# Two-layer graph attention network with layer norms and MLP blocks

A Trainium2 kernel in raw Bass, and a series of changes to it. Each change is traced through the code, then its result is given.

`setup` loads the edge lists and node features, transposes the source indices through the tensor engine and stores them as int32 in `src_t`. `project_nodes` normalises tiles of 128 nodes, projects them, and has the sync engine store one row per node to `tables[0]`: for each head 128 features, a 1.0 and an attention term. `edge_pass` then has GPSIMD gather rows of `tables[layer]` by the indices in `src_t` while the other engines score edges and accumulate into nodes; every layer but the last writes `tables[layer + 1]`. Inside a phase, counted semaphores order producers and consumers, and DMA completions are counted in 16s. Each phase ends in `end_phase`, which clears the semaphores and runs a barrier over all engines.

## The inputs

The reference program's inputs, by name, type and shape:

~~~text
x: float32 [3125, 128]
src: int32 [100000]
dst: int32 [100000]
L0_gnn_ln1_g: float32 [2, 128]
L0_gnn_ln1_b: float32 [2, 128]
L0_gnn_Wl: float32 [2, 128, 256]
L0_gnn_bl: float32 [2, 256]
L0_gnn_Wr: float32 [2, 128, 256]
L0_gnn_br: float32 [2, 256]
L0_gnn_att: float32 [2, 2, 128]
L0_gnn_gat_b: float32 [2, 256]
L0_gnn_proj_W: float32 [2, 256, 128]
L0_gnn_proj_b: float32 [2, 128]
L0_gnn_ln2_g: float32 [2, 128]
L0_gnn_ln2_b: float32 [2, 128]
L0_gnn_W1: float32 [2, 128, 512]
L0_gnn_b1: float32 [2, 512]
L0_gnn_W2: float32 [2, 512, 128]
L0_gnn_b2: float32 [2, 128]
~~~

## The kernel

This version passes the check below. Parts that the changes do not touch are left out, as marked.

~~~python
from contextlib import ExitStack
import concourse.bass as bass
from concourse import mybir
F32 = mybir.dt.float32
BF16 = mybir.dt.bfloat16
I32 = mybir.dt.int32
I16 = mybir.dt.int16
ALU = mybir.AluOpType
ACT = mybir.ActivationFunctionType
AX = mybir.AxisListType.X
P = 128
N, D, H, L, MLP, E = 3125, 128, 2, 2, 512, 100000
HD = H * D
EPS = 1e-5
SLOPE = 0.2
K = 2
UE = K * P
NU = -(-E // UE)
UJ = -(-NU // P)
ULAST = E - (NU - 1) * UE
W = 32
S = 16
HW = H * W
NB = -(-N // W)
NT = -(-N // P)
NP = NT * P
M = 2
ROWS = 20
TILE = 16
NO = -(-(NU + 1) // M)
RING = 16
RELS = 4
TJ = -(-E // (P * P))
EFULL = (TJ - 1) * P * P
ETILES = (E - EFULL) // P
EREST = E - EFULL - ETILES * P
RC = D + 2
PAD = 1 << 13
BIG = 2.0 ** 100
TOP = 2.0 ** 96
SLOTS = 32
TRASH = SLOTS
DRIFT = 32
REST_ROWS = N - (NT - 1) * P
PIECES = -(-P // REST_ROWS)
LAST_WIN = (N - 1) // S - 1
LOST_SLOT = (LAST_WIN + 1) % SLOTS
LOST = (LAST_WIN - SLOTS + 1) // 8 + 1
CUBE = 0.044715
ROOT = 0.7978845608028654
UT = 5
assert NT % UT == 0 and N * UE == 8 * E and RING * 8 == P and K == 2 and RING % M == 0 and ROWS % M == 0 and NU % M == 1
def gnn(nc, x, src, dst, ln1_g, ln1_b, Wl, bl, Wr, br, att, gat_b, proj_W, proj_b, ln2_g, ln2_b, W1, b1,
        W2, b2, out):
    tables = [nc.dram_tensor(f"table{i}", (NP + P, H * RC), F32, kind="Internal").ap() for i in range(L)]
    xr_splits = [nc.dram_tensor(f"xr_split{i}", (3 * (NP + P), HD), BF16, kind="Internal").ap() for i in range(L)]
    x_mid = nc.dram_tensor("x_mid", (NP + P, D), F32, kind="Internal").ap()
    rel_d = nc.dram_tensor("rel_d", (UJ * P * UE,), I16, kind="Internal").ap()
    cyc_d = nc.dram_tensor("cyc_d", (UJ * P * UE,), I16, kind="Internal").ap()
    with ExitStack() as ctx:
        def sb(name, shape, dt):
            return ctx.enter_context(nc.sbuf_tensor(name, shape, dt))
        ident = sb("ident", [P, P], F32)
        ones = sb("ones", [P, P], F32)
        src_t = sb("src_t", [P, TJ, P], I32)
        win_col = sb("win_col", [P, 1], F32)
        win_col0 = sb("win_col0", [P, 1], F32)
        less = sb("less", [P, 1], F32)
        mask_w = sb("mask_w", [P, HW], BF16)
        sel = sb("sel", [P, H, 3, W], F32)
# ... lines 71 to 99 left out
        psum_z = [ctx.enter_context(nc.psum_tensor(f"psum{i}", [P, 512], F32)) for i in range(8)]
        sems = []
        def end_phase():
            nums = sorted(q.num for q in sems)
            runs = [i for i in range(len(nums)) if i == 0 or nums[i] != nums[i - 1] + 1] + [len(nums)]
            for i, j in zip(runs, runs[1:]):
                nc.gpsimd.dma_reset(range(nums[i], nums[j - 1] + 1))
                nc.gpsimd.sem_clear(range(nums[i], nums[j - 1] + 1))
            nc.all_engine_barrier()
            sems.clear()
        names = [0]
        def scratch(build, *args):
            names[0] += 1
            with ExitStack() as inner:
                def sbi(name, shape, dt):
                    return inner.enter_context(nc.sbuf_tensor(f"{name}_{names[0]}", shape, dt))
                with ExitStack() as si:
                    def semi(name):
                        sems.append(si.enter_context(nc.semaphore(f"{name}_{names[0]}")))
                        return sems[-1]
                    build(nc, sbi, semi, psum_z, *args)
                    end_phase()
# ... lines 122 to 151 left out
def setup(nc, sb, sem, ps, wts, given, g):
# ... lines 153 to 214 left out
    NFULL = N // P
    FU = NU // P
    LISTS = 16 * 5
    with nc.Block() as block:
        @block.sync
        def _(sp):
            sp.wait_ge(pads, 3)
            sp.dma_start(dst_u[:, 0:FU, :], g["dst"][0:FU * P * UE].rearrange("(j p e) -> p j e", p=P, e=UE)
                         ).then_inc(units_in, 16)
            sp.dma_start(dst_u[0:NU - 1 - FU * P, FU, :],
                         g["dst"][FU * P * UE:(NU - 1) * UE].rearrange("(p e) -> p e", e=UE)).then_inc(units_in, 16)
            sp.dma_start(dst_u[NU - 1 - FU * P:NU - FU * P, FU, 0:ULAST],
                         g["dst"][(NU - 1) * UE:E].rearrange("(p e) -> p e", p=1)).then_inc(units_in, 16)
            m = EFULL + ETILES * P
            sp.dma_start(src_d[:, 0:TJ - 1, :], g["src"][0:EFULL].rearrange("(j c p) -> c j p", c=P, p=P)
                         ).then_inc(lists_in, 16)
            sp.dma_start(src_d[0:ETILES, TJ - 1, :], g["src"][EFULL:m].rearrange("(c p) -> c p", p=P)
                         ).then_inc(lists_in, 16)
            sp.dma_start(src_d[ETILES:ETILES + 1, TJ - 1, 0:EREST], g["src"][m:E].rearrange("(c p) -> c p", c=1)
                         ).then_inc(lists_in, 16)
            sp.dma_start(xs[:, 0:NFULL, :], g["x"][0:NFULL * P, :].rearrange("(t p) d -> p t d", p=P)
                         ).then_inc(lists_in, 16)
            sp.dma_start(xs[0:N - NFULL * P, NFULL, :], g["x"][NFULL * P:N, :]).then_inc(lists_in, 16)
            for layer in range(L):
                load_weights(sp, wts[layer], given, layer, weights_in)
            sp.wait_ge(units_in, 16 * 3)
            sp.wait_ge(lists_in, LISTS)
            sp.wait_ge(rel_ready, 1)
            sp.dma_start(g["rel_d"].rearrange("(j p e) -> p j e", p=P, e=UE), rel_h[:, :, :]).then_inc(rel_out, 16)
            sp.wait_ge(cyc_ready, 1)
            sp.dma_start(g["cyc_d"].rearrange("(j p e) -> p j e", p=P, e=UE), cyc_h[:, :, :]).then_inc(rel_out, 16)
            sp.wait_ge(weights_in, 16 * 17 * L)
            sp.wait_ge(rel_out, 32)
        @block.gpsimd
        def _(pool):
            n = [0]
            def const(ins):
                n[0] += 1
                ins.then_inc(consts, 1)
                pool.wait_ge(consts, n[0])
            pool.memset(dst_u[:, FU, :], PAD).then_inc(pads, 1)
            pool.memset(src_d[:, TJ - 1, :], 0).then_inc(pads, 1)
            pool.memset(xs[:, NFULL, :], 0.0).then_inc(pads, 1)
            const(pool.memset(g["ident"][:, :], 0.0))
            const(pool.affine_select(out=g["ident"][:, :], in_=g["ident"][:, :], compare_op=ALU.not_equal, fill=1.0,
                                     base=0, pattern=[[-1, P]], channel_multiplier=1))
            const(pool.memset(g["ones"][:, :], 1.0))
            const(pool.iota(row_i[:, :], [[0, 1]], base=0, channel_multiplier=1))
            const(pool.iota(third_i[:, :], [[0, 1]], base=0, channel_multiplier=171))
            const(pool.memset(g["less"][0:3 * W, :], 0.0))
            const(pool.memset(g["less"][3 * W:P, :], 1.0))
            const(pool.memset(mask_f[:, :], 0.0))
            for h in range(H):
                const(pool.affine_select(out=mask_f[3 * W:P, h * W:h * W + W], in_=mask_f[3 * W:P, h * W:h * W + W],
                                         compare_op=ALU.not_equal, fill=-BIG, base=0, pattern=[[-1, W]],
                                         channel_multiplier=1))
            const(pool.tensor_copy(g["mask_w"][:, :], mask_f[:, :]))
            const(pool.memset(g["sel"][:, :, :, :], 0.0))
            for t in range(K):
                for h in range(H):
                    o = t * HW + h * W
                    const(pool.affine_select(out=g["sel"][o:o + W, h, :, :], in_=g["sel"][o:o + W, h, :, :],
                                             compare_op=ALU.not_equal, fill=1.0, base=0, pattern=[[0, 3], [-1, W]],
                                             channel_multiplier=1))
            const(pool.memset(g["sel"][:, :, 0, S:W], 0.0))
            const(pool.memset(g["sel"][:, :, 2, 0:S], 0.0))
            const(pool.memset(g["eps_t"][:, :], EPS))
            const(pool.memset(g["nm"][:, :], TOP))
            const(pool.iota(g["tile_no"][:, :], [[1, NT]], base=0, channel_multiplier=0,
                            allow_small_or_imprecise_dtypes=True))
            const(pool.iota(unit_no[:, :], [[8, NU]], base=0, channel_multiplier=0,
                            allow_small_or_imprecise_dtypes=True))
            const(pool.iota(slot_no[:, :], [[8, NT + 1]], base=0, channel_multiplier=0))
            pool.wait_ge(chain, 1)
            pool.tensor_tensor(falls[:, :, 0:UE - 1], dst_f[:, :, 0:UE - 1], dst_f[:, :, 1:UE], ALU.subtract
                               ).then_inc(falls_ready, 1)
            pool.wait_ge(lists_in, LISTS)
            pool.tensor_copy(src_f[:, :, :], src_d[:, :, :]).then_inc(src_cast, 1)
            pool.memset(g["acc"][:, :, :], 0.0).then_inc(acc_clear, 1)
            pool.wait_ge(acc_clear, 1)
        CONSTS = 17 + (K + 1) * H
        @block.vector
        def _(v):
            n = [0]
            def link(ins):
                n[0] += 1
                ins.then_inc(chain, 1)
                v.wait_ge(chain, n[0])
# ... lines 303 to 330 left out
            v.tensor_scalar(g["neg_mean"][:, :], g["sums"][:, :], -1.0 / D, None, ALU.mult).then_inc(averaged, 1)
            link(v.scalar_tensor_tensor(junk[:, :], win_f[:, :], -float(S), last[:, :], ALU.mult, ALU.add))
            link(v.tensor_scalar(junk2[:, :], junk[:, :], W - 0.5, 0.0, ALU.is_ge, ALU.add, accum_out=bad[:, 0:1]))
            link(v.scalar_tensor_tensor(junk[:, 0:NU - 2], last[:, 0:NU - 2], 0.0, first[:, 2:NU], ALU.add, ALU.is_ge,
# ... lines 335 to 345 left out
            v.wait_ge(order_spread, 1)
            link(v.tensor_copy(bad[:, 3:4], ps[2][:, 0:1]))
            link(v.tensor_reduce(g["gen"][:, :], bad[:, :], AX, ALU.add))
            link(v.tensor_scalar(g["gen"][:, :], g["gen"][:, :], 1.0, None, ALU.min))
# ... lines 350 to 373 left out
            link(v.tensor_scalar(ring_f[:, :], g["at_x0"][:, :], 1.0, None, ALU.add))
            link(v.tensor_copy(ring_i[:, :], ring_f[:, :]))
            link(v.tensor_scalar(ring_i[:, :], ring_i[:, :], SLOTS - 1, None, ALU.bitwise_and))
            link(v.tensor_copy(g["at_s0"][:, :], ring_i[:, :]))
            link(v.tensor_scalar(far[:, :], g["gen"][:, :], TRASH - 1.0, None, ALU.mult))
            link(v.tensor_scalar(g["at_a0"][:, :], g["at_s0"][:, :], far[0:1, 0:1], None, ALU.add))
            link(v.tensor_scalar(slot_no[:, :], slot_no[:, :], SLOTS - 1, None, ALU.bitwise_and))
            link(v.tensor_copy(g["tab_s0"][:, :], slot_no[:, :]))
        @block.scalar
        def _(act):
            act.wait_ge(falls_ready, 1)
            act.activation(falls[:, :, 0:UE - 1], falls[:, :, 0:UE - 1], ACT.Relu, accum_out=uns[:, :]
                           ).then_inc(order_ready, 1)
            for j in range(TJ):
                act.wait_ge(turned, j + 1)
                act.copy(src_t[:, j, :], ps[3 + j % 2][:, 0:P]).then_inc(copied, 1)
            act.wait_ge(averaged, 1)
            def tick(k, at, turn):
                i = at(0)
                hold(act, squared, i)
                act.activation(ps[7][:, 0:D], tile(xs, i), ACT.Square, bias=g["neg_mean"][:, bass.ds(i, 1)],
                               accum_out=g["var"][:, bass.ds(i, 1)]).then_inc(squared, 1)
            tiles(act, tick, 0, 0)
            act.wait_ge(squared, NT)
        @block.tensor
        def _(pe):
            pe.wait_ge(consts, CONSTS)
            pe.wait_ge(ends_ready, 1)
            for q in range(2):
                for j in range(UJ):
                    m = pe.matmul(ps[q][:, j * P:j * P + P], ends[:, q, j:j + 1].to_broadcast([P, P]),
                                  g["ident"][:, :], start=True, stop=True)
            m.then_inc(ends_spread, 1)
            pe.wait_ge(order_ready, 1)
            pe.matmul(ps[2][:, 0:1], g["ones"][:, :], uns[:, :], start=True, stop=True).then_inc(order_spread, 1)
            pe.wait_ge(src_cast, 1)
            for j in range(TJ):
                if j >= 2:
                    pe.wait_ge(copied, j - 1)
                pe.transpose(ps[3 + j % 2][:, 0:P], src_f[:, j, :], g["ident"][:, :]).then_inc(turned, 1)
def hold(eng, semaphore, value, gate=None):
    if isinstance(value, int) and value <= 0:
        return
    eng.wait_ge(semaphore, value)
    if gate is not None:
        eng.sem_inc(gate)
def tiles(eng, tick, lo, tail):
    for k in range(2 * UT):
        tick(k % UT, lambda c, k=k: k + c, k // UT)
    with eng.Fori(2, NT // UT) as g:
        r = {c: eng.snap(g * UT + c) for c in range(lo, UT + 1)}
        for k in range(UT):
            tick(k, lambda c, k=k: r[k + c], g)
    for k in range(tail):
        tick(k, lambda c, k=k: NT + k + c, NT // UT)
def has(i, lag):
    return not isinstance(i, int) or 0 <= i - lag < NT
def tile(ap, i):
    return ap[:, bass.ds(i, 1), :].rearrange("p a d -> p (a d)")
def row_bc(ap, n):
    return ap.unsqueeze(2).to_broadcast([ap.shape[0], ap.shape[1], n])
def load_weights(sp, w, given, layer, done):
    l1 = slice(layer, layer + 1)
    def column(i, name):
        return w["gcol"][:, i:i + 1], given[name][l1].rearrange("l f -> f l")
    for to, of in [
        (w["wlr"][:, 0:HD], given["Wl"][l1].rearrange("l d f -> (l d) f")),
        (w["wlr"][:, HD:2 * HD], given["Wr"][l1].rearrange("l d f -> (l d) f")),
# ... lines 442 to 456 left out
    ]:
        sp.dma_start(to, of, allow_slow_non_contiguous=True).then_inc(done, 16)
def project_nodes(nc, sb, sem, ps, wts, s):
    chain = sem("chain")
# ... lines 461 to 470 left out
    split_ready = sem("split_ready")
    row_out = [sem(f"row_out{i}") for i in range(UT)]
    split_out = [sem(f"split_out{i}") for i in range(UT)]
    state = sem("state")
    att_ready = sem("att_ready")
    begun = sem("begun")
    moved = sem("moved")
    gate = sem("gate")
    wa_ready = sem("wa_ready")
    dots_ready = sem("dots_ready")
    dots_read = sem("dots_read")
    dots = sb("dots", [P, 2 * H, P], F32)
    wa = sb("wa", [P, H], F32)
    ba = sb("ba", [P, H, 1], F32)
    xn = sb("xn", [P, UT, P], F32)
    hT = sb("hT", [P, UT, P], F32)
    row = sb("row", [P, UT, H, RC], F32)
    xrf = sb("xrf", [P, UT, HD], F32)
    rest = sb("rest", [P, UT, HD], F32)
    split = sb("split", [P, UT, 3, HD], BF16)
    w = wts[0]
    xs, neg_mean, rstd = s["xs"], s["neg_mean"], s["rstd"]
    bank_t = [0, 1, 2, 0, 1]
    bank_p = [3, 4, 5, 3, 4]
    bank_d = [6, 7, 6, 7, 6]
    with nc.Block() as block:
        @block.sync
        def _(sp):
            def tick(k, at, turn):
                i = at(0)
                if has(i, 3):
                    hold(sp, row_ready, at(-2), gate)
                    sp.dma_start(s["tables"][0][bass.ds(at(-3) * P, P), :],
                                 row[:, (k - 3) % UT, :, :].rearrange("p h c -> p (h c)")
                                 ).then_inc(row_out[(k - 3) % UT], 16)
                if has(i, 5):
                    hold(sp, split_ready, at(-4), gate)
                    sp.dma_start(s["xr_splits"][0][bass.ds(at(-5) * (3 * P), 3 * P), :
                                               ].rearrange("(n q) c -> n (q c)", q=3),
                                 split[:, k, :, :].rearrange("p q c -> p (q c)")).then_inc(split_out[k], 16)
            tiles(sp, tick, -5, 5)
            for k in range(UT):
                sp.wait_ge(row_out[k], 16 * (NT // UT))
                sp.wait_ge(split_out[k], 16 * (NT // UT))
        @block.gpsimd
        def _(pool):
            reset_state(pool, s, begun)
            pool.memset(row[:, :, :, D:D + 1], 1.0).then_inc(state, 1)
            for i in range(L):
                for h in range(H):
                    pool.tensor_scalar(wts[i]["att_w"][:, h * W:h * W + W],
                                       wts[i]["att_col"][:, h:h + 1].to_broadcast([P, W]), SLOPE - 1.0, None, ALU.mult
                                       ).then_inc(att_ready, 1)
            pool.wait_ge(att_ready, L * H)
            def tick(k, at, turn):
                i = at(0)
                if has(i, 3):
                    kk = (k - 3) % UT
                    hold(pool, hi_ready, at(-2), gate)
                    hold(pool, mid_ready, at(-7), gate)
                    pool.tensor_tensor(rest[:, kk, :], xrf[:, kk, :], split[:, kk, 0, :], ALU.subtract
                                       ).then_inc(rest_ready, 1)
                if has(i, 4):
                    kk = (k - 4) % UT
                    hold(pool, mid_ready, at(-3), gate)
                    pool.tensor_tensor(split[:, kk, 2, :], rest[:, kk, :], split[:, kk, 1, :], ALU.subtract
                                       ).then_inc(split_ready, 1)
            tiles(pool, tick, -7, 4)
        @block.vector
        def _(v):
            n = [0]
            def link(ins):
                n[0] += 1
                ins.then_inc(chain, 1)
                v.wait_ge(chain, n[0])
            for h in range(H):
                v.tensor_tensor_reduce(dots[:, h, :], w["wlr"][:, h * D:h * D + D], w["att_row"][:, h * D:h * D + D],
                                       -SLOPE, 0.0, ALU.mult, ALU.add, wa[:, h:h + 1]).then_inc(wa_ready, 1)
                v.tensor_tensor_reduce(dots[:, H + h, :], w["blr"][:, h * D:h * D + D],
                                       w["att_row"][:, h * D:h * D + D], -SLOPE, 0.0, ALU.mult, ALU.add,
                                       ba[:, h, :]).then_inc(wa_ready, 1)
            v.wait_ge(wa_ready, 2 * H)
            v.wait_ge(std_ready, 1)
            link(v.reciprocal(rstd[:, :], rstd[:, :]))
            v.wait_ge(state, 1)
            def tick(k, at, turn):
                i = at(0)
                if has(i, 0):
                    hold(v, xn_turned, at(-4))
                    v.tensor_scalar(xn[:, k, :], tile(xs, i), neg_mean[:, bass.ds(i, 1)], rstd[:, bass.ds(i, 1)],
                                    ALU.add, ALU.mult).then_inc(xn_ready, 1)
                if has(i, 2):
                    kk = (k - 2) % UT
                    pp = ps[bank_p[kk]]
                    hold(v, proj_ready, at(-1))
                    hold(v, row_out[kk], (turn if k >= 2 else turn - 1) * 16)
                    hold(v, dots_ready, at(-1))
                    v.tensor_tensor(row[:, kk, :, D + 1:RC],
                                    ps[bank_d[kk]][:, 0:H].rearrange("p (h c) -> p h c", h=H), ba[:, :, :], ALU.add
                                    ).then_inc(dots_read, 1)
                    v.tensor_tensor(row[:, kk, :, 0:D], pp[:, 0:HD].rearrange("p (h d) -> p h d", h=H),
                                    w["blr"][:, 0:HD].rearrange("p (h d) -> p h d", h=H), ALU.add
                                    ).then_inc(row_ready, 1)
                    hold(v, rest_ready, at(-6))
                    v.tensor_tensor(xrf[:, kk, :], pp[:, HD:2 * HD], w["blr"][:, HD:2 * HD], ALU.add
                                    ).then_inc(proj_read, 1)
            tiles(v, tick, -6, 2)
            set_dests(v, s, 0, moved, reset_tables(v, s, 0, begun, moved))
        @block.scalar
        def _(act):
            act.activation(rstd[:, :], s["var"][:, :], ACT.Sqrt, bias=s["eps_t"][:, 0:1], scale=1.0 / D
                           ).then_inc(std_ready, 1)
            def tick(k, at, turn):
                i = at(0)
                if has(i, 0):
                    hold(act, xn_turned, at(1))
                    hold(act, proj_ready, at(-4))
                    act.activation(hT[:, k, :], ps[bank_t[k]][:, 0:P], ACT.Identity, bias=w["gcol"][:, 1:2],
                                   scale=w["gcol"][:, 0:1]).then_inc(h_ready, 1)
                if has(i, 3):
                    kk = (k - 3) % UT
                    hold(act, proj_read, at(-2))
                    hold(act, split_out[kk], (turn if k >= 3 else turn - 1) * 16)
                    act.copy(split[:, kk, 0, :], xrf[:, kk, :]).then_inc(hi_ready, 1)
                if has(i, 4):
                    kk = (k - 4) % UT
                    hold(act, rest_ready, at(-3))
                    act.copy(split[:, kk, 1, :], rest[:, kk, :]).then_inc(mid_ready, 1)
            tiles(act, tick, -4, 4)
        @block.tensor
        def _(pe):
            pe.wait_ge(wa_ready, 2 * H)
            def tick(k, at, turn):
                i = at(0)
                if has(i, 0):
                    hold(pe, xn_ready, at(1))
                    hold(pe, h_ready, at(-1))
                    pe.transpose(ps[bank_t[k]][:, 0:P], xn[:, k, :], s["ident"][:, :]).then_inc(xn_turned, 1)
                if has(i, 1):
                    kk = (k - 1) % UT
                    hold(pe, h_ready, at(0))
                    hold(pe, proj_read, at(-2))
                    hold(pe, dots_read, at(-1) if kk == 0 else at(-2))
                    pe.matmul(ps[bank_d[kk]][:, 0:H], hT[:, kk, :], wa[:, :], start=True, stop=True
                              ).then_inc(dots_ready, 1)
                    pe.matmul(ps[bank_p[kk]][:, :], hT[:, kk, :], w["wlr"][:, :], start=True, stop=True
                              ).then_inc(proj_ready, 1)
            tiles(pe, tick, -2, 1)
def reset_state(pool, s, state):
    pool.memset(s["step"][:, :], 0.0).then_inc(state, 1)
    pool.memset(s["count"][:, :], 0.0).then_inc(state, 1)
    pool.tensor_copy(s["win_col"][:, :], s["win_col0"][:, :]).then_inc(state, 1)
    pool.tensor_copy(s["at_x"][:, :], s["at_x0"][:, :]).then_inc(state, 1)
    pool.tensor_copy(s["at_s"][:, :], s["at_s0"][:, :]).then_inc(state, 1)
    pool.tensor_copy(s["at_a"][:, :], s["at_a0"][:, :]).then_inc(state, 1)
    pool.wait_ge(state, 6)
def reset_tables(v, s, layer, state, moved):
    v.memset(s["fresh"][:, 0:1], TOP).then_inc(moved, 1)
    v.memset(s["acc"][:, 0, :], 0.0).then_inc(moved, 1)
    v.tensor_scalar(s["tab_x"][:, :], s["at_x0"][:, :], 3.0 * S, None, ALU.mult).then_inc(moved, 1)
    v.tensor_copy(s["tab_a"][:, :], s["at_a0"][:, :]).then_inc(moved, 1)
    v.tensor_copy(s["tab_s"][:, :], s["tab_s0"][:, :]).then_inc(moved, 1)
    v.wait_ge(state, 6)
    return make_dests(v, s, layer, moved, 5)
def begin_layer(nc, sb, sem, ps, s, layer):
    state = sem("state")
    moved = sem("moved")
    with nc.Block() as block:
        @block.gpsimd
        def _(pool):
            reset_state(pool, s, state)
        @block.vector
        def _(v):
            set_dests(v, s, layer, moved, reset_tables(v, s, layer, state, moved))
# ... lines 645 to 661 left out
def set_dests(v, s, layer, moved, n):
    v.wait_ge(moved, n)
    for q in range(PIECES if layer == L - 1 else 1):
        v.tensor_scalar(s["tab_d"][:, q, :], s["dest"][:, q, :], float(lost_row(layer)), None, ALU.add
                        ).then_inc(moved, 1)
        n += 1
    v.wait_ge(moved, n)
def lost_row(layer):
    return (NT - 1) * P if layer == L - 1 else NP
def of_step(w):
    return [u for u in range(w * M, w * M + M) if 0 <= u < NU]
def step_of(u):
    return u // M
def node_step(t):
    return min(step_of(t * TILE + 20), NO - 1) + 10
def edge_pass(nc, sb, sem, ps, wts, s, layer):
# ... lines 678 to 741 left out
    else:
# ... lines 743 to 753 left out
        split_ready = sem("split_ready")
        row_out = [sem(f"row_out{i}") for i in range(2)]
        split_out = [sem(f"split_out{i}") for i in range(2)]
    rows = sb("rows", [P, ROWS // M, K, M, H, RC], F32)
    lin = sb("lin", [P, 2, K, M * HW], F32)
    relb = sb("relb", [P, RING, UE], I16)
# ... lines 760 to 772 left out
    nm, acc = s["nm"], s["acc"]
    def two(name, shape, dt=F32):
        return [sb(f"{name}{i}", [P] + shape, dt) for i in range(2)]
    xo = two("xo", [D])
    stg = two("stg", [9, D + 1])
    rden = two("rden", [H, 1])
    an = two("an", [H, D])
    gT = two("gT", [H, P])
    y1 = sb("y1", [P, D], F32)
    x1 = two("x1", [D])
    sums = sb("sums", [P, 4], F32)
    mean = sb("mean", [P, 4], F32)
# ... lines 785 to 789 left out
    junk2 = sb("junk2", [P, D], F32)
    xn2 = two("xn2", [D])
    h2 = two("h2", [P])
    am = two("am", [MLP])
    am2 = sb("am2", [P, MLP], F32)
    arg = two("arg", [MLP])
    ge = two("ge", [MLP // P, P])
    y2 = sb("y2", [P, D], F32)
    x2 = two("x2", [D])
    xn1 = two("xn1", [D])
    if last:
        x0 = two("x0", [D])
        xe = two("xe", [D])
    else:
        xe = x2
        h1 = two("h1", [P])
        row = two("row", [H, RC])
        dots = sb("dots", [P, H, D], F32)
        xrf = two("xrf", [HD])
        rest = two("rest", [HD])
        split = two("split", [3, HD], BF16)
    END = node_step(NT - 1) + 19
    def scores(g):
        return ps[2 + g % 2]
    TAIL = NO - 5
    def sum_bank(w):
        return ps[1] if w >= TAIL and (w - TAIL) % 2 == 0 else ps[5]
    def bank(t):
        return ps[6 + t % 2] if t < NT - 1 else ps[0]
    def col2(t):
        return 0 if t % 2 == 0 else 2
    def col1(t):
        return 3 if t % 2 == 0 else 1
    def nodes(i, at):
        return [t for t in range(NT) if node_step(t) + at == i]
    def place(u):
        return u % (4 * M)
    def ring(u):
        return u // M % (ROWS // M)
    with nc.Block() as block:
        @block.gpsimd
        def _(pool):
            for u in range(NU):
                if u >= 3 * M:
                    pool.wait_ge(z_ready, u - 3 * M + 1)
                for t in range(K):
                    c = u * K + t
                    pool.indirect_dma_start(rows[:, ring(u), t, u % M, :, :].rearrange("p h c -> p (h c)"), None,
                                            s["tables"][layer][0:NP, :],
                                            bass.IndirectOffsetOnAxis(ap=s["src_t"][:, c // P, c % P:c % P + 1], axis=0)
                                            ).then_inc(rows_in[u % ROWS], 16)
            for k in range(ROWS):
                pool.wait_ge(rows_in[k], len(range(k, NU, ROWS)) * 16 * K)
        @block.sync
        def _(sp):
            def rels(i):
                n = min(RELS, NU - i)
                c = i % RING // RELS
                hold(sp, z_ready, i + RELS - RING)
                sp.dma_start(relb[0:3 * W, RELS * c:RELS * c + n, :].rearrange("p k e -> p (k e)"),
                             s["rel_d"][i * UE:(i + n) * UE].partition_broadcast(3 * W)).then_inc(rel_in[c], 16)
                sp.dma_start(relb[3 * W:P, RELS * c:RELS * c + n, :].rearrange("p k e -> p (k e)"),
                             s["cyc_d"][i * UE:(i + n) * UE].partition_broadcast(W)).then_inc(rel_in[c], 16)
            def ranges(i):
                for u in of_step(i):
                    x = sp.value_load(s["tab_x"][0:1, u:u + 1], min_val=0, max_val=3 * S * (NP // S - 2))
                    hold(sp, z_ready, u - 4 * M + 1)
                    sp.dma_start(xrw[:, place(u), :], s["xr_splits"][layer][bass.ds(x, 3 * W), :]
                                 ).then_inc(xr_in[place(u)], 16)
            rels(0)
# ... lines 860 to 862 left out
            for i in range(END):
# ... lines 864 to 872 left out
                if last:
# ... lines 874 to 877 left out
                    for t in nodes(i, 13):
                        sp.wait_ge(xn1_ready, t + 1)
                        if t == NT - 1:
                            for c in range(2):
                                sp.wait_ge(y_out[c], 16 * PIECES * len(range(c, NT - 1, 2)))
                        for q in range(1 if t == NT - 1 else PIECES):
                            n = min(REST_ROWS, P - q * REST_ROWS)
                            to = sp.value_load(s["tab_d"][0:1, q, t:t + 1], min_val=0, max_val=N - n)
                            sp.dma_start(s["out"][bass.ds(to, n), :], xn1[t % 2][q * REST_ROWS:q * REST_ROWS + n, :]
                                         ).then_inc(y_out[t % 2], 16)
                else:
                    for t in nodes(i, 11):
                        to = sp.value_load(s["tab_d"][0:1, 0, t:t + 1], min_val=0, max_val=NP)
                        sp.wait_ge(x2_ready, t + 1)
                        sp.dma_start(s["x_mid"][bass.ds(to, P), :], x2[t % 2][:, :]).then_inc(x2_out[t % 2], 16)
                    for t in nodes(i, 16):
                        to = sp.value_load(s["tab_d"][0:1, 0, t:t + 1], min_val=0, max_val=NP)
                        sp.wait_ge(row_ready, t + 1)
                        sp.dma_start(s["tables"][layer + 1][bass.ds(to, P), :],
                                     row[t % 2][:, :, :].rearrange("p h c -> p (h c)")).then_inc(row_out[t % 2], 16)
                    for t in nodes(i, 18):
                        to = sp.value_load(s["tab_d"][0:1, 0, t:t + 1], min_val=0, max_val=NP)
                        sp.wait_ge(split_ready, t + 1)
                        sp.dma_start(s["xr_splits"][layer + 1][bass.ds(to * 3, 3 * P), :
                                                               ].rearrange("(n q) c -> n (q c)", q=3),
                                     split[t % 2][:, :, :].rearrange("p q c -> p (q c)")).then_inc(split_out[t % 2], 16)
            sp.sem_inc(listed)
            for k in range(4 * M):
                sp.wait_ge(xr_in[k], 16 * len(range(k, NU, 4 * M)))
            for c in range(RING // RELS):
                sp.wait_ge(rel_in[c], 32 * (-(-(NU - RELS * c) // RING)))
            for c in range(2):
                n = len(range(c, NT, 2))
                sp.wait_ge(xo_in[c], 16 * n)
                if last:
                    sp.wait_ge(x0_in[c], 16 * n)
                    sp.wait_ge(y_out[c], 16 * (PIECES * n - (PIECES - 1 if c == (NT - 1) % 2 else 0)))
                else:
                    sp.wait_ge(x2_out[c], 16 * n)
                    sp.wait_ge(row_out[c], 16 * n)
                    sp.wait_ge(split_out[c], 16 * n)
        @block.tensor
        def _(pe):
# ... lines 921 to 940 left out
            def project(u):
                z = ps[u % M]
                pe.wait_ge(rows_in[u % ROWS], (u // ROWS + 1) * (16 * K))
                pe.wait_ge(xr_in[place(u)], (u // (4 * M) + 1) * 16)
# ... lines 945 to 1038 left out
        def _(act):
            def relu(u):
                act.wait_ge(z_ready, u + 1)
                hold(act, score_ready, u // M)
                act.activation(lz[:, u % M, :], ps[u % M][:, :], ACT.Relu).then_inc(lz_ready, 1)
            for i in range(END):
                new = of_step(i - 1)
# ... lines 1046 to 1054 left out
                for t in nodes(i, 6):
                    act.wait_ge(xn2_turned, t + 1)
                    hold(act, up_ready, t - 1)
                    act.activation(h2[t % 2][:, :], bank(t)[:, 0:P], ACT.Identity, bias=w["gcol"][:, 3:4],
                                   scale=w["gcol"][:, 2:3]).then_inc(h2_ready, 1)
                for t in nodes(i, 14):
                    if not last:
                        act.wait_ge(xn1_turned, t + 1)
                        hold(act, next_proj, t - 1)
                        act.activation(h1[t % 2][:, :], bank(t)[:, 0:P], ACT.Identity, bias=wn["gcol"][:, 1:2],
                                       scale=wn["gcol"][:, 0:1]).then_inc(h1_ready, 1)
                for t in nodes(i, 6):
                    if t in (NT - 3, NT - 1):
# ... lines 1068 to 1094 left out
                for t in nodes(i, 8):
                    act.wait_ge(arg_ready, t + 1)
                    act.activation(arg[t % 2][:, :], arg[t % 2][:, :], ACT.Tanh, scale=ROOT).then_inc(tanh_ready, 1)
                    if t in (NT - 3, NT - 1):
                        q = 0 if t == NT - 3 else 1
# ... lines 1100 to 1111 left out
                if new:
                    n = len(new) * HW
                    act.wait_ge(score_ready, i - 1)
                    hold(act, ex_ready, i - 5)
                    act.copy(hold_s[0:n, (i - 2) % 4, :], scores(i - 2)[0:n, 0:UE]).then_inc(held, 1)
                old = of_step(i - 4)
                if old:
# ... lines 1119 to 1121 left out
                    act.activation(ex[0:n, (i - 4) % 2, :], hold_s[0:n, c, :], ACT.Exp, bias=peak[0:n, c:c + 1],
                                   scale=-1.0).then_inc(ex_ready, 1)
                new = of_step(i)
                if new:
# ... lines 1126 to 1132 left out
                for t in nodes(i, -2):
# ... lines 1134 to 1138 left out
                    o = act.value_load(s["tab_s"][0:1, t + 1:t + 2], min_val=0, max_val=SLOTS - 8)
                    act.copy(stg[t % 2][:, 8, :], acc[:, bass.ds(o, 1), :].rearrange("p a c -> p (a c)")).then_inc(staged, 1)
                for t in nodes(i, 10):
                    act.wait_ge(mean1_ready, t + 1)
# ... lines 1143 to 1152 left out
                if not last:
                    for t in nodes(i, 15):
                        act.wait_ge(xrf_ready, t + 1)
                        hold(act, split_out[t % 2], t // 2 * 16)
                        act.copy(split[t % 2][:, 0, :], xrf[t % 2][:, :]).then_inc(hi_ready, 1)
                    for t in nodes(i, 16):
                        act.wait_ge(rest_ready, t + 1)
                        act.copy(split[t % 2][:, 1, :], rest[t % 2][:, :]).then_inc(mid_ready, 1)
        @block.vector
        def _(v):
            def one_hot(i):
                for u in of_step(i):
                    if u % RELS == 0 or u == of_step(i)[0]:
                        v.wait_ge(rel_in[u % RING // RELS], (u // RING + 1) * 32)
                    m = v.tensor_scalar(oh[:, u % (3 * M), :], relb[:, u % RING, :], s["win_col"][:, 0:1],
                                        s["less"][:, 0:1], ALU.is_equal, ALU.subtract)
                m.then_inc(oh_ready, 1)
# ... lines 1170 to 1197 left out
            def slots_of(b):
                return [v.value_load(s["tab_a"][0:1, u:u + 1], min_val=0, max_val=TRASH) for u in of_step(b)]
            def next_pass():
                v.wait_ge(added, NO)
                v.scalar_tensor_tensor(hop[:, :], s["at_s"][:, :], float(TRASH), s["at_a"][:, :], ALU.add, ALU.subtract
                                       ).then_inc(moved, 1)
                v.wait_ge(moved, 1)
                v.tensor_tensor(hop[:, :], hop[:, :], s["at_a"][:, :], ALU.subtract).then_inc(moved, 1)
                v.wait_ge(moved, 2)
                v.scalar_tensor_tensor(s["at_a"][:, :], hop[:, :], s["gen"][0:1, :], s["at_a"][:, :], ALU.mult, ALU.add
                                       ).then_inc(moved, 1)
                v.tensor_scalar(s["at_x"][:, :], s["at_x"][:, :], s["step"][0:1, :], float(NP // S - 2), ALU.add, ALU.min
                                ).then_inc(moved, 1)
                v.tensor_scalar(s["at_s"][:, :], s["at_s"][:, :], s["step"][0:1, :], None, ALU.add).then_inc(moved, 1)
                v.scalar_tensor_tensor(s["win_col"][:, :], s["step"][:, :], float(S), s["win_col"][:, :], ALU.mult, ALU.add
                                       ).then_inc(moved, 1)
                v.tensor_scalar(s["fresh"][:, 0:1], s["fresh"][:, 0:1], s["sign"][:, 0:1], None, ALU.mult
                                ).then_inc(moved, 1)
            def next_tables():
                v.wait_ge(moved, 7)
                v.tensor_scalar(hop[:, :], s["at_s"][:, :], SLOTS - 0.5, float(-SLOTS), ALU.is_ge, ALU.mult
                                ).then_inc(moved, 1)
                v.scalar_tensor_tensor(s["step"][:, :], s["gen"][:, :], 2.0, s["step"][:, :], ALU.mult, ALU.subtract
# ... lines 1221 to 1227 left out
                v.tensor_scalar(ci[:, :], s["at_s"][0:1, 0:1], SLOTS / 2, None, ALU.add).then_inc(moved, 1)
                v.wait_ge(moved, 14)
                v.tensor_scalar(ci[:, :], ci[:, :], SLOTS - 8, None, ALU.bitwise_and).then_inc(moved, 1)
                v.wait_ge(moved, 15)
                v.tensor_copy(cf[:, :], ci[:, :]).then_inc(moved, 1)
                v.wait_ge(moved, 16)
                v.tensor_scalar(tf[:, :], s["tab_s0"][:, :], -1.0, cf[:, 0:1], ALU.mult, ALU.add).then_inc(moved, 1)
                v.wait_ge(moved, 17)
                v.tensor_scalar(tf[:, :], tf[:, :], s["step"][0:1, :], 0.5, ALU.mult, ALU.mult).then_inc(moved, 1)
                return make_dests(v, s, layer, moved, 18)
            v.tensor_copy(nm[:, 0:1], nm[:, (NU - 1) // M % 8 * M + (NU - 1) % M + 1:
                                         (NU - 1) // M % 8 * M + (NU - 1) % M + 2]).then_inc(carried, 1)
            b, halves = [0], [0]
            if not last:
                for i in range(2):
                    v.memset(row[i][:, :, D:D + 1], 1.0).then_inc(ones_set, 1)
            if layer == 0:
                v.memset(xo[(NT - 1) % 2][:, :], 0.0).then_inc(begun, 1)
            if last:
                v.memset(x0[(NT - 1) % 2][:, :], 0.0).then_inc(begun, 1)
            v.wait_ge(carried, 1)
            v.wait_ge(begun, 1)
            one_hot(0)
            slots = []
            for i in range(END):
                old, here = of_step(i - 8), slots
                if old:
                    v.wait_ge(sums_ready, i - 7)
                    hold(v, added, i - 8)
                for u, j in zip(old, here):
                    a = acc[:, bass.ds(j, 1), :].rearrange("p a c -> p (a c)")
                    c = u % M * (D + 1)
                    m = v.scalar_tensor_tensor(a, a, s["keep"][:, u:u + 1], sum_bank(i - 8)[:, c:c + D + 1], ALU.mult,
# ... lines 1261 to 1389 left out
_INS = ['x', 'src', 'dst', 'L0_gnn_ln1_g', 'L0_gnn_ln1_b', 'L0_gnn_Wl', 'L0_gnn_bl', 'L0_gnn_Wr', 'L0_gnn_br',
        'L0_gnn_att', 'L0_gnn_gat_b', 'L0_gnn_proj_W', 'L0_gnn_proj_b', 'L0_gnn_ln2_g', 'L0_gnn_ln2_b', 'L0_gnn_W1',
        'L0_gnn_b1', 'L0_gnn_W2', 'L0_gnn_b2']
_OUTS = [((N, D), 'float32')]
def kernel(**inputs):
# ... lines 1395 to 1400 left out
    for name in _INS:
        a = _np.ascontiguousarray(inputs[name])
        arrays[f"in_{name}_dram"] = a
        args.append(nc.dram_tensor(f"in_{name}_dram", a.shape, _mybir.dt.from_np(a.dtype), kind="ExternalInput").ap())
    for i, (shape, dtype) in enumerate(_OUTS):
        dt = _mybir.dt.from_np(_np.dtype(dtype))
        args.append(nc.dram_tensor(f"out_{i}_dram", shape, dt, kind="ExternalOutput").ap())
# ... lines 1408 to 1412 left out
~~~

## The check

Each version is built for the chip and then run in the instruction-level simulator with its race detector on. The run must end, and the outputs must be finite and agree with the reference within bounds. A version can fail by a data race (a PSUM bank conflict among them), a semaphore race, a deadlock, NaN or inf, wrong values, a read of memory that it has not written, or a refusal by the build. The simulator fills memory that was never written with NaN and refuses most reads of bytes that still belong to an earlier tile.

## Change 1, to the kernel above

~~~diff
--- before.py
+++ after.py
@@ -35,6 +35,8 @@
 ETILES = (E - EFULL) // P
 EREST = E - EFULL - ETILES * P
 RC = D + 2
+PART = 64
+PITCH = -(-H * RC // PART) * PART
 PAD = 1 << 13
 BIG = 2.0 ** 100
 TOP = 2.0 ** 96
@@ -52,7 +54,7 @@
 assert NT % UT == 0 and N * UE == 8 * E and RING * 8 == P and K == 2 and RING % M == 0 and ROWS % M == 0 and NU % M == 1
 def gnn(nc, x, src, dst, ln1_g, ln1_b, Wl, bl, Wr, br, att, gat_b, proj_W, proj_b, ln2_g, ln2_b, W1, b1,
         W2, b2, out):
-    tables = [nc.dram_tensor(f"table{i}", (NP + P, H * RC), F32, kind="Internal").ap() for i in range(L)]
+    tables = [nc.dram_tensor(f"table{i}", (NP + P, PITCH), F32, kind="Internal").ap() for i in range(L)]
     xr_splits = [nc.dram_tensor(f"xr_split{i}", (3 * (NP + P), HD), BF16, kind="Internal").ap() for i in range(L)]
     x_mid = nc.dram_tensor("x_mid", (NP + P, D), F32, kind="Internal").ap()
     rel_d = nc.dram_tensor("rel_d", (UJ * P * UE,), I16, kind="Internal").ap()
@@ -386,7 +388,8 @@
                            ).then_inc(order_ready, 1)
             for j in range(TJ):
                 act.wait_ge(turned, j + 1)
-                act.copy(src_t[:, j, :], ps[3 + j % 2][:, 0:P]).then_inc(copied, 1)
+                act.activation(src_t[:, j, :], ps[3 + j % 2][:, 0:P], ACT.Copy, scale=float(PITCH // PART)
+                               ).then_inc(copied, 1)
             act.wait_ge(averaged, 1)
             def tick(k, at, turn):
                 i = at(0)
@@ -484,7 +487,8 @@
     ba = sb("ba", [P, H, 1], F32)
     xn = sb("xn", [P, UT, P], F32)
     hT = sb("hT", [P, UT, P], F32)
-    row = sb("row", [P, UT, H, RC], F32)
+    padded = sb("row", [P, UT, PITCH], F32)
+    row = padded[:, :, 0:H * RC].rearrange("p k (h c) -> p k h c", c=RC)
     xrf = sb("xrf", [P, UT, HD], F32)
     rest = sb("rest", [P, UT, HD], F32)
     split = sb("split", [P, UT, 3, HD], BF16)
@@ -501,7 +505,7 @@
                 if has(i, 3):
                     hold(sp, row_ready, at(-2), gate)
                     sp.dma_start(s["tables"][0][bass.ds(at(-3) * P, P), :],
-                                 row[:, (k - 3) % UT, :, :].rearrange("p h c -> p (h c)")
+                                 padded[:, (k - 3) % UT, :]
                                  ).then_inc(row_out[(k - 3) % UT], 16)
                 if has(i, 5):
                     hold(sp, split_ready, at(-4), gate)
@@ -515,6 +519,7 @@
         @block.gpsimd
         def _(pool):
             reset_state(pool, s, begun)
+            pool.memset(padded[:, :, H * RC:PITCH], 0.0).then_inc(state, 1)
             pool.memset(row[:, :, :, D:D + 1], 1.0).then_inc(state, 1)
             for i in range(L):
                 for h in range(H):
@@ -552,7 +557,7 @@
             v.wait_ge(wa_ready, 2 * H)
             v.wait_ge(std_ready, 1)
             link(v.reciprocal(rstd[:, :], rstd[:, :]))
-            v.wait_ge(state, 1)
+            v.wait_ge(state, 2)
             def tick(k, at, turn):
                 i = at(0)
                 if has(i, 0):
@@ -803,7 +808,8 @@
     else:
         xe = x2
         h1 = two("h1", [P])
-        row = two("row", [H, RC])
+        padded = two("row", [PITCH])
+        row = [padded[i][:, 0:H * RC].rearrange("p (h c) -> p h c", c=RC) for i in range(2)]
         dots = sb("dots", [P, H, D], F32)
         xrf = two("xrf", [HD])
         rest = two("rest", [HD])
@@ -835,7 +841,7 @@
                 for t in range(K):
                     c = u * K + t
                     pool.indirect_dma_start(rows[:, ring(u), t, u % M, :, :].rearrange("p h c -> p (h c)"), None,
-                                            s["tables"][layer][0:NP, :],
+                                            s["tables"][layer][0:NP, :].rearrange("n (a c) -> (n a) c", c=PART),
                                             bass.IndirectOffsetOnAxis(ap=s["src_t"][:, c // P, c % P:c % P + 1], axis=0)
                                             ).then_inc(rows_in[u % ROWS], 16)
             for k in range(ROWS):
@@ -893,7 +899,7 @@
                     for t in nodes(i, 16):
                         to = sp.value_load(s["tab_d"][0:1, 0, t:t + 1], min_val=0, max_val=NP)
                         sp.wait_ge(row_ready, t + 1)
-                        sp.dma_start(s["tables"][layer + 1][bass.ds(to, P), :],
+                        sp.dma_start(s["tables"][layer + 1][bass.ds(to, P), 0:H * RC],
                                      row[t % 2][:, :, :].rearrange("p h c -> p (h c)")).then_inc(row_out[t % 2], 16)
                     for t in nodes(i, 18):
                         to = sp.value_load(s["tab_d"][0:1, 0, t:t + 1], min_val=0, max_val=NP)
~~~

The rows of `tables` are widened to `PITCH` floats, the indices in `src_t` are scaled by `PITCH // PART`, and the gather addresses the table through rows of `PART` floats. Two things are to be checked: whether every float that the gather fetches from `tables[1]` has been written, and whether each scaled index in `src_t` lands on the start of its node's row.

`H * RC` is 260 and `PITCH` is 320. The sync engine's store to `tables[layer + 1]` writes columns `0:H * RC`, that is 0 to 259, from `row[t % 2]`. The gather's destination `rows[:, ring(u), t, u % M, :, :]` holds 2 × 130 = 260 floats per partition, so a run that starts at column 0 ends at column 259. The store's row ranges `bass.ds(to, P)` are those of the passing kernel, so every fetched float is written, and the uncleared tail of `padded` is not read. For `tables[0]` all 320 columns are stored, and `v.wait_ge(state, 2)` counts both GPSIMD memsets before the first `row_ready`.

The activation computes `func(scale * in + bias)` (the Trainium skill, "ScalarE: Activation LUTs"), with scale 5.0 and node numbers up to 3124. Products up to 15620 are exact in fp32 and int32. The view has 3200 × 5 = 16000 rows of 64 floats, and row 5n begins at float 320n, the start of node n. The last run ends at float 999,939 of 1,024,000.

Verdict: it passes the check.

Result: the version passed the check.

## Change 2, on top of change 1

This one passes the check and is taken as given; some later changes start from it.

~~~diff
--- before.py
+++ after.py
@@ -899,8 +899,8 @@
                     for t in nodes(i, 16):
                         to = sp.value_load(s["tab_d"][0:1, 0, t:t + 1], min_val=0, max_val=NP)
                         sp.wait_ge(row_ready, t + 1)
-                        sp.dma_start(s["tables"][layer + 1][bass.ds(to, P), 0:H * RC],
-                                     row[t % 2][:, :, :].rearrange("p h c -> p (h c)")).then_inc(row_out[t % 2], 16)
+                        sp.dma_start(s["tables"][layer + 1][bass.ds(to, P), :],
+                                     padded[t % 2][:, :]).then_inc(row_out[t % 2], 16)
                     for t in nodes(i, 18):
                         to = sp.value_load(s["tab_d"][0:1, 0, t:t + 1], min_val=0, max_val=NP)
                         sp.wait_ge(split_ready, t + 1)
@@ -1246,6 +1246,7 @@
             b, halves = [0], [0]
             if not last:
                 for i in range(2):
+                    v.memset(padded[i][:, H * RC:PITCH], 0.0).then_inc(ones_set, 1)
                     v.memset(row[i][:, :, D:D + 1], 1.0).then_inc(ones_set, 1)
             if layer == 0:
                 v.memset(xo[(NT - 1) % 2][:, :], 0.0).then_inc(begun, 1)
~~~

## Change 3, to the kernel above

~~~diff
--- before.py
+++ after.py
@@ -35,6 +35,7 @@
 ETILES = (E - EFULL) // P
 EREST = E - EFULL - ETILES * P
 RC = D + 2
+PITCH = -(-H * RC // 64) * 64
 PAD = 1 << 13
 BIG = 2.0 ** 100
 TOP = 2.0 ** 96
@@ -52,7 +53,7 @@
 assert NT % UT == 0 and N * UE == 8 * E and RING * 8 == P and K == 2 and RING % M == 0 and ROWS % M == 0 and NU % M == 1
 def gnn(nc, x, src, dst, ln1_g, ln1_b, Wl, bl, Wr, br, att, gat_b, proj_W, proj_b, ln2_g, ln2_b, W1, b1,
         W2, b2, out):
-    tables = [nc.dram_tensor(f"table{i}", (NP + P, H * RC), F32, kind="Internal").ap() for i in range(L)]
+    tables = [nc.dram_tensor(f"table{i}", (NP + P, PITCH), F32, kind="Internal").ap() for i in range(L)]
     xr_splits = [nc.dram_tensor(f"xr_split{i}", (3 * (NP + P), HD), BF16, kind="Internal").ap() for i in range(L)]
     x_mid = nc.dram_tensor("x_mid", (NP + P, D), F32, kind="Internal").ap()
     rel_d = nc.dram_tensor("rel_d", (UJ * P * UE,), I16, kind="Internal").ap()
@@ -500,7 +501,7 @@
                 i = at(0)
                 if has(i, 3):
                     hold(sp, row_ready, at(-2), gate)
-                    sp.dma_start(s["tables"][0][bass.ds(at(-3) * P, P), :],
+                    sp.dma_start(s["tables"][0][bass.ds(at(-3) * P, P), 0:H * RC],
                                  row[:, (k - 3) % UT, :, :].rearrange("p h c -> p (h c)")
                                  ).then_inc(row_out[(k - 3) % UT], 16)
                 if has(i, 5):
@@ -835,7 +836,7 @@
                 for t in range(K):
                     c = u * K + t
                     pool.indirect_dma_start(rows[:, ring(u), t, u % M, :, :].rearrange("p h c -> p (h c)"), None,
-                                            s["tables"][layer][0:NP, :],
+                                            s["tables"][layer][0:NP, :].rearrange("n (a c) -> (n a) c", c=64),
                                             bass.IndirectOffsetOnAxis(ap=s["src_t"][:, c // P, c % P:c % P + 1], axis=0)
                                             ).then_inc(rows_in[u % ROWS], 16)
             for k in range(ROWS):
@@ -893,7 +894,7 @@
                     for t in nodes(i, 16):
                         to = sp.value_load(s["tab_d"][0:1, 0, t:t + 1], min_val=0, max_val=NP)
                         sp.wait_ge(row_ready, t + 1)
-                        sp.dma_start(s["tables"][layer + 1][bass.ds(to, P), :],
+                        sp.dma_start(s["tables"][layer + 1][bass.ds(to, P), 0:H * RC],
                                      row[t % 2][:, :, :].rearrange("p h c -> p (h c)")).then_inc(row_out[t % 2], 16)
                     for t in nodes(i, 18):
                         to = sp.value_load(s["tab_d"][0:1, 0, t:t + 1], min_val=0, max_val=NP)
~~~

The rows of `tables` are widened to `PITCH` floats, both stores write columns `0:H * RC`, and the gather views the table as rows of 64 floats, with `src_t` left as it was. Two things are to be checked: whether an index in `src_t` times the view's row length reaches its node's row, and whether the gather reads only floats that the stores wrote.

`src_t` is still filled by `act.copy(src_t[:, j, :], ps[3 + j % 2][:, 0:P])`, so it holds the node number n. The view `"n (a c) -> (n a) c", c=64` makes index n start at float 64n, while a row of `tables` now has `PITCH` = 320 floats and node n begins at float 320n. The two agree only for n = 0. Otherwise the run begins in row n // 5 at column 64 × (n % 5).

The layer-0 store fills `tables[0]` in columns `0:H * RC`, 0 to 259, and leaves columns 260 to 319 of each row unwritten. The destination in `rows` takes 260 floats per partition. A run from column 0 stays inside the written part; runs from columns 64, 128, 192 and 256 all cross columns 260 to 319. Every source node with n % 5 other than 0 therefore brings in 60 floats of NaN from `tables[0]`.

The misplaced rows alone would give wrong values, but the NaN is met first, when layer 0's gather moves these runs.

Verdict: it produces NaN or inf.

Result: the version produced NaN or inf.

~~~text
NonfiniteError: table0 has 5880 nan elements, 17.668269230769234% of the runs that the gather moves
~~~

## Change 4, on top of change 2

~~~diff
--- before.py
+++ after.py
@@ -557,7 +557,7 @@
             v.wait_ge(wa_ready, 2 * H)
             v.wait_ge(std_ready, 1)
             link(v.reciprocal(rstd[:, :], rstd[:, :]))
-            v.wait_ge(state, 2)
+            v.wait_ge(state, 1)
             def tick(k, at, turn):
                 i = at(0)
                 if has(i, 0):
~~~

The vector engine in `project_nodes` now waits for one increment of `state` instead of two before its loop. Two things are to be checked: whether the memset of column `D` of `row` to 1.0 is ordered before the sync engine's store of `padded` to `tables[0]`, and whether the memset of the tail `H * RC:PITCH` is ordered before that same store.

GPSIMD increments `state` twice, in this order: after `pool.memset(padded[:, :, H * RC:PITCH], 0.0)` and after `pool.memset(row[:, :, :, D:D + 1], 1.0)`. The sync engine's first store, at i = 3, waits for `row_ready` ≥ 1 and reads all of `padded[:, 0, :]`, column `D` of both heads included. That increment comes from the vector engine at i = 2, behind `proj_ready` ≥ 1 and `dots_ready` ≥ 1. Its holds on `row_out[0]` and `rest_ready` have values of 0 or less and return at once. The tensor and scalar engines get there through `wa_ready`, `xn_ready`, `xn_turned` and `h_ready`, none of which GPSIMD increments. The only link to GPSIMD is `v.wait_ge(state, 1)`, which the first increment satisfies. The memset of column `D` is thus unordered against the store that reads it.

The tail memset carries that first increment. Each core takes the two memsets in order, so `state` ≥ 1 puts the tail before `row_ready` and before the store. The race is on column `D` of `row`, which the store can send to `tables[0]` before the 1.0 is there.

Verdict: it fails with a data race.

Result: the version failed with a data race.

~~~text
RaceCondition: Single-core race (core 0)
READ(row_2) without proper synchronization with prior op WRITE(row_2) which is Pool instruction #42, but this READ is only synchronized with Pool instructions through #41. The current op is SDMA packets on HWDGE queue of SP (qSPDynamicHW) engines 0,1,2,3,4,5,6,7,8,9,10,11,12,13,14,15 (#44 on engine 0).
Prior Instruction I-706 :  PL Memset out=[dt.float32@row_2_set+128:[[1600, 128], [320, 5], [130, 2]]] mode=Const constant=1065353216  update:S[state_2]++1
Current Instruction I-515 :  SP DMACopy out=[dt.float32@table0_set:[[320, 128], [1, 320]]] in=[dt.float32@row_2_set:[[1600, 128], [1, 320]]] queue=qSPDynamicHW mode=Copy oob_is_err=True cce_op=AluOpType.bypass single_packet=False ant_dge_precooked=True  update:S[row_out0_2]+=16
~~~

## Change 5, on top of change 2

~~~diff
--- before.py
+++ after.py
@@ -388,8 +388,7 @@
                            ).then_inc(order_ready, 1)
             for j in range(TJ):
                 act.wait_ge(turned, j + 1)
-                act.activation(src_t[:, j, :], ps[3 + j % 2][:, 0:P], ACT.Copy, scale=float(PITCH // PART)
-                               ).then_inc(copied, 1)
+                act.copy(src_t[:, j, :], ps[3 + j % 2][:, 0:P]).then_inc(copied, 1)
             act.wait_ge(averaged, 1)
             def tick(k, at, turn):
                 i = at(0)
~~~

The scalar engine in `setup` now copies the transposed indices into `src_t` without the factor `PITCH // PART`, while the gather keeps its view of `PART` floats per row. Two things are to be checked: whether an unscaled index in `src_t` selects the start of its node's row in that view, and whether `act.copy` stores exact integers in `src_t`.

The gather views `tables[layer]` through `"n (a c) -> (n a) c"` with c = `PART` = 64, so index n starts at float 64n. A table row has `PITCH` = 320 floats, and node n begins at float 320n. With n unscaled, the run starts in row n // 5 at column 64 × (n % 5), which is the right place only for n = 0. Node 5 fetches the row of node 1. Node 1 fetches columns 64 to 319 of row 0 and four floats of row 1, so the position of head 0's 1.0, column 128, receives column 192, a feature of head 1.

`act.copy` moves fp32 integers of at most 3124 into int32, which is exact, so `src_t` holds true node numbers in the wrong unit. The largest run ends at 3124 × 64 + 259 = 200,195 of 1,024,000 floats, so no access leaves the table. In the version it starts from, both stores fill all 320 columns with cleared tails, so the misplaced runs carry written data. The attention sums are formed from other nodes' floats, and the output disagrees with the reference.

Verdict: it gives wrong values.

Result: the version gave wrong values.

~~~text
output 0 (3125, 128): relative error 8.957e-01 (under 2e-2 is asked for); farthest at (805, 49): -2.9237754344940186 for 3.160287618637085
~~~
